# Output stores and x prefetch on the sync queue, and rescheduled group-norm statistics around the scan

A Trainium2 kernel in raw Bass, reviewed for correctness before it was run.

## The reference

~~~python
import numpy as np
import jax
import jax.numpy as jnp
def _softmax(x, axis=-1):
    return jax.nn.softmax(x, axis=axis)
def _gelu(x):
    return jax.nn.gelu(x, approximate=True)
def _silu(x):
    return jax.nn.silu(x)
def _sigmoid(x):
    return jax.nn.sigmoid(x)
def _layernorm(x, axis=-1, eps=1e-05):
    m = jnp.mean(x, axis=axis, keepdims=True)
    v = jnp.var(x, axis=axis, keepdims=True)
    return (x - m) / jnp.sqrt(v + eps)
def _scatter_add(tgt, idx, src, axis=0):
    return tgt.at[idx].add(src)
def _segment_sum(src, seg, n):
    return jax.ops.segment_sum(src, seg, n)
kernel_name = 'mk_conv_preact_d2_conv_nhwc128_r2_40e1d7'
def setup_inputs(seed: int=0):
    np.random.seed(seed)
    _w = jnp.asarray
    def _rec_inputs():
        import jax
        import jax.numpy as jnp
        _gk = jax.random.key(seed)
        x = -7.109e-05 + 0.9999 * jax.random.normal(jax.random.fold_in(_gk, 1), (16, 64, 128, 64), jnp.float32)
        return x
    x = _rec_inputs()
    def _L0_conv_setup():
        import jax, jax.numpy as jnp
        import numpy as np
        GAMMA = 4
        def _rel_indices(n):
            idx = jnp.arange(n, dtype=jnp.float32)
            d = idx[None, :] - idx[:, None]
            return jnp.stack([d, d * d], axis=-1)
        key = jax.random.key(seed)
        k1, k2, k3, k4 = jax.random.split(key, 4)
        b, w, n, c = (16, 64, 128, 64)
        x = jax.random.normal(k1, (b, w, n, c), dtype=jnp.float32)
        att_std = 0.01
        attention_centers = att_std * jax.random.normal(k2, (GAMMA, 1), dtype=jnp.float32)
        attention_spreads = 1.0 + att_std * jax.random.normal(k3, (GAMMA, 1), dtype=jnp.float32)
        token_proj_n_bias = 0.01 * jax.random.normal(k4, (1, n, 1), dtype=jnp.float32)
        return {'x': x, 'attention_centers': attention_centers, 'attention_spreads': attention_spreads, 'token_proj_n_bias': token_proj_n_bias}
    _L0_conv_all = _L0_conv_setup()
    _L0_conv_in = {k: v for k, v in _L0_conv_all.items() if k in ('attention_centers', 'attention_spreads', 'token_proj_n_bias')}
    del _L0_conv_all
    def _L1_conv_setup():
        import jax, jax.numpy as jnp
        import numpy as np
        B, H, W_DIM, C = (8, 64, 128, 64)
        K = 9
        def conv1d_same(y, W):
            return jax.lax.conv_general_dilated(y, W, window_strides=(1,), padding='SAME', dimension_numbers=('NWC', 'WIO', 'NWC'))
        key = jax.random.key(seed)
        kx, kw = jax.random.split(key)
        x = jax.random.normal(kx, (B, H, W_DIM, C), dtype=jnp.float32)
        W = jax.random.normal(kw, (K, C, C), dtype=jnp.float32) * 0.02
        return {'x': x, 'W': W}
    _L1_conv_all = _L1_conv_setup()
    _L1_conv_in = {k: v for k, v in _L1_conv_all.items() if k in ('W',)}
    del _L1_conv_all
    return {'x': x, 'L0_conv_attention_centers': _L0_conv_in['attention_centers'], 'L0_conv_attention_spreads': _L0_conv_in['attention_spreads'], 'L0_conv_token_proj_n_bias': _L0_conv_in['token_proj_n_bias'], 'L1_conv_W': _L1_conv_in['W']}
def reference(x, L0_conv_attention_centers, L0_conv_attention_spreads, L0_conv_token_proj_n_bias, L1_conv_W):
    import jax
    import jax.numpy as jnp
    def _L0_conv_ref(x, attention_centers, attention_spreads, token_proj_n_bias):
        import jax, jax.numpy as jnp
        import numpy as np
        GAMMA = 4
        def _rel_indices(n):
            idx = jnp.arange(n, dtype=jnp.float32)
            d = idx[None, :] - idx[:, None]
            return jnp.stack([d, d * d], axis=-1)
        b, w, n, c = x.shape
        s = attention_centers.shape[0]
        v = c // s
        pos_proj = -0.5 * jnp.concatenate([-2.0 * attention_centers * attention_spreads, attention_spreads], axis=-1)
        rel = _rel_indices(n)
        pos_score = jnp.einsum('mnd,sd->mns', rel, pos_proj)
        posmap = jax.nn.softmax(pos_score, axis=1)
        xr = x.reshape(b, w, n, v, s)
        out = jnp.einsum('mns,bwnvs->bwmvs', posmap, xr)
        out = out + token_proj_n_bias[None, :, :, :, None]
        return out.reshape(b, w, n, c)
    def _L1_conv_ref(x, W):
        import jax, jax.numpy as jnp
        import numpy as np
        B, H, W_DIM, C = (8, 64, 128, 64)
        K = 9
        def conv1d_same(y, W):
            return jax.lax.conv_general_dilated(y, W, window_strides=(1,), padding='SAME', dimension_numbers=('NWC', 'WIO', 'NWC'))
        rows = jnp.moveaxis(x, 1, 0)
        row0 = rows[0]
        def step(carry, row):
            new = row + jax.nn.relu(conv1d_same(carry, W))
            return (new, new)
        _, outs = jax.lax.scan(step, row0, rows[1:])
        out = jnp.concatenate([row0[None], outs], axis=0)
        return jnp.moveaxis(out, 0, 1)
    def _gn(v, G=32, eps=1e-05):
        B_, H_, W_, C_ = v.shape
        g = v.reshape(B_, H_, W_, G, C_ // G)
        m = jnp.mean(g, axis=(1, 2, 4), keepdims=True)
        s = jnp.var(g, axis=(1, 2, 4), keepdims=True)
        return ((g - m) / jnp.sqrt(s + eps)).reshape(v.shape)
    def _ln_c(v, eps=1e-06):
        m = jnp.mean(v, axis=-1, keepdims=True)
        s = jnp.var(v, axis=-1, keepdims=True)
        return (v - m) / jnp.sqrt(s + eps)
    def _ln_t(v, eps=1e-05):
        m = jnp.mean(v, axis=-1, keepdims=True)
        s = jnp.var(v, axis=-1, keepdims=True)
        return (v - m) / jnp.sqrt(s + eps)
    def _to_tokens(v):
        B_, H_, W_, C_ = v.shape
        return v.reshape(B_, H_ * W_, C_)
    def _from_tokens(t, like):
        return t.reshape(like.shape)
    x = x + _L0_conv_ref(_gn(x), L0_conv_attention_centers, L0_conv_attention_spreads, L0_conv_token_proj_n_bias)
    x = x + _L1_conv_ref(_gn(x), L1_conv_W)
    return x
_drawn_inputs = setup_inputs
def setup_inputs(seed=0):
    import zlib
    import numpy as np
    out = dict(_drawn_inputs(seed))
    spreads = {}
    factors = {'L0_conv_attention_centers': 8.0,
     'L0_conv_attention_spreads': 8.0,
     'L0_conv_token_proj_n_bias': 7.959}
    for name, (base, spread) in spreads.items():
        noise = np.random.default_rng([zlib.crc32(name.encode()), seed]).standard_normal(out[name].shape)
        drawn = base * np.exp(spread * noise) if base else spread * noise
        out[name] = jnp.asarray(drawn.astype(out[name].dtype))
    for name, factor in factors.items():
        out[name] = (out[name] * factor).astype(out[name].dtype)
    return out
~~~

## The kernel before

This version passed the check below.

Parts that the change does not touch are left out, as marked.

~~~python
import concourse.bass as bass
from concourse import mybir
from contextlib import ExitStack
def mix_and_scan_kernel(nc: bass.Bass, x: bass.AP, centers: bass.AP, spreads: bass.AP,
                        token_bias: bass.AP, conv_w: bass.AP, out: bass.AP):
    f32 = mybir.dt.float32
    f32r = mybir.dt.float32r
    i32 = mybir.dt.int32
    ALU = mybir.AluOpType
    ACT = mybir.ActivationFunctionType
    AX = mybir.AxisListType
    B, H, N, C = x.shape
    S = centers.shape[0]
    V = C // S
    K = conv_w.shape[0]
    PAD = (K - 1) // 2
    P = 128
    J = N // 2
    G = 32
    CG = C // G
    EPS = 1e-5
    D = PAD + 1
    EDGE = PAD // 2
    W = B // 2
    NS = 2
    WS = W // NS
    SW = WS * J
    STEPS = 8
    ITERS = H // STEPS
    CH = 4
    CR = H // CH
    CC = CR * C
    HR = CR // 2
    RG = 2
    GROUPS = STEPS // RG
    TU = 2 * CH
    HALF_COUNT = H // 2 * CG
    x_nat = x.rearrange("b h n c -> n b h c")
    out_pairs = out.rearrange("b h (j q) c -> b h j (q c)", q=2)
    with ExitStack() as ctx:
        def sb(name, shape, dt=f32):
            return ctx.enter_context(nc.sbuf_tensor(name, shape, dt))
        def pb(name):
            return ctx.enter_context(nc.psum_tensor(name, [P, 512], f32))
        def sem(name):
            return ctx.enter_context(nc.semaphore(name))
# ... lines 47 to 53 left out
        JP = J + 2 * EDGE
# ... lines 55 to 57 left out
        total = [sb(f"total{s}", [P, SW]) for s in range(NS)]
        staged = sb("staged", [P, 2, NS * SW])
        ident = sb("ident", [P, P])
        st1 = sb("st1", [P, 2, G, 3])
# ... lines 62 to 65 left out
        std1 = sb("std1", [P, G])
        guess1 = sb("guess1", [P, G])
        square1 = sb("square1", [P, G])
        ratio1 = sb("ratio1", [P, G])
        rstd1 = sb("rstd1", [P, G])
        rstd1_c = sb("rstd1_c", [P, 2, G, CG])
        mean_rstd = sb("mean_rstd", [P, 2, G, CG])
        shift1 = sb("shift1", [P, 2])
        st2 = sb("st2", [P, 2 * CH, 6])
        mv = sb("mv", [P, 2])
        dev_c = sb("dev_c", [P, 1])
        var_p = sb("var_p", [P, 1])
        var2 = sb("var2", [P, 1])
        rstd2 = sb("rstd2", [P, B])
        shift2 = sb("shift2", [P, B])
        bias_col = sb("bias_col", [P, 1])
        half_power = sb("half_power", [P, 1])
        inv256 = sb("inv256", [P, P])
        minus_avg = sb("minus_avg", [P, 1])
        group_avg = sb("group_avg", [P, 2, G, CG])
        w_raw = x1_paired[:, 0:D * P].rearrange("p (d m) -> p d m", d=D)
        at = D * P
        def scratch(n):
            nonlocal at
            at += n
# ... lines 91 to 130 left out
        setup_done = sem("setup_done")
        x_loaded = [[sem(f"x_loaded{e}_{c}") for c in range(CH)] for e in range(2)]
        stats1_done = sem("stats1_done")
        mean1_ps = sem("mean1_ps")
# ... lines 135 to 145 left out
        mean_rstd_ready = sem("mean_rstd_ready")
        shift1_in_ps = sem("shift1_in_ps")
        shift1_ready = sem("shift1_ready")
        xs_ready = sem("xs_ready")
        mix_done = [sem(f"mix_done{n}") for n in range(2)]
        x1_done = [sem(f"x1_done{n}") for n in range(2)]
        in_turned = sem("in_turned")
        in_kept = sem("in_kept")
        stats2_done = sem("stats2_done")
        mv_ready = sem("mv_ready")
        mean2_ps = sem("mean2_ps")
        dev_c_ready = sem("dev_c_ready")
        var_p_ready = sem("var_p_ready")
        var2_in_ps = sem("var2_in_ps")
        var2_ready = sem("var2_ready")
        rstd2_ready = sem("rstd2_ready")
        shift2_ready = sem("shift2_ready")
        rows_ready = sem("rows_ready")
        conv_done = [sem(f"conv_done{s}") for s in range(NS)]
        carry_ready = [sem(f"carry_ready{s}") for s in range(NS)]
        high_ready = [sem(f"high_ready{s}") for s in range(NS)]
        low_ready = [sem(f"low_ready{s}") for s in range(NS)]
        total_ready = [sem(f"total_ready{s}") for s in range(NS)]
        out_turned = sem("out_turned")
        out_staged = sem("out_staged")
        stored = [sem(f"stored{n}") for n in range(2)]
        def x1_unit(wave, b, c, u):
            if wave == 1:
                v = x1_paired[:, bass.ds(b * (H * J) + (c * CR + u * HR) * J, HR * J)]
                return v.rearrange("p (h j) -> p h j", j=J)
            v = x1_paired[:, :].rearrange("p (h w j) -> p h w j", w=W, j=J)
            v = v[:, c * CR + u * HR:c * CR + (u + 1) * HR, bass.ds(b, 1), :]
            return v.rearrange("p h w j -> p h (w j)")
        def x1_rows(wave, it, row, n, b0, nb):
            if wave == 0:
                v = x1_paired[:, bass.ds(it * (STEPS * W * J) + row * W * J, n * W * J)]
                return v.rearrange("p (h w j) -> p h w j", h=n, w=W)[:, :, b0:b0 + nb, :]
            v = x1_paired[:, :].rearrange("p (w h j) -> p h w j", w=W, j=J)
            return v[:, bass.ds(it * STEPS + row, n), b0:b0 + nb, :]
        def alone(eng, done):
            eng.wait_ge(done, 1)
        def held(eng, n):
            return n if isinstance(n, int) else eng.to_reg(n)
        def is_zero(n):
            return isinstance(n, int) and n == 0
        def is_last(it):
            return isinstance(it, int) and it == ITERS - 1
        block = ctx.enter_context(nc.Block())
        @block.sync
        def _(sp):
            def load_chunk(b, e, c):
                if not (isinstance(b, int) and b < 2):
                    turned = held(sp, TU * b - 2 * TU + 2 * c + 2)
                    alone(sp, w_zeroed)
                    sp.wait_ge(in_turned, turned)
                sp.dma_start(x_sb[:, e, c * CC:(c + 1) * CC].rearrange("n (h c) -> n h c", c=C),
                             x_nat[:, bass.ds(b, 1), c * CR:(c + 1) * CR, :].rearrange("n b h c -> n (b h) c")
                             ).then_inc(x_loaded[e][c], 16)
            for c in range(CH):
                load_chunk(0, 0, c)
            sp.wait_ge(w_zeroed, 1)
            for q in range(2):
                for o in range(2):
                    ds = [d for d in range(D) if 0 <= 2 * d + q - o < K]
                    k0 = 2 * ds[0] + q - o
                    sp.dma_start(w_raw[q * C:(q + 1) * C, ds[0]:ds[-1] + 1, o * C:(o + 1) * C],
                                 conv_w[k0:k0 + 2 * len(ds) - 1:2, :, :].rearrange("k c o -> c k o")
                                 ).then_inc(w_loaded, 16)
            for c in range(CH):
                load_chunk(1, 1, c)
            with sp.Fori(1, B // 2) as pair:
                for e in range(2):
                    for c in range(CH):
                        load_chunk(2 * pair + e, e, c)
        @block.gpsimd
        def _(pool):
            nc.gpsimd.memset(ident[:, :], 0.0).then_inc(pool_chain, 1)
            nc.gpsimd.memset(group_of, 0.0).then_inc(pool_chain, 1)
            pool.wait_ge(pool_chain, 2)
            nc.gpsimd.affine_select(out=ident[:, :], in_=ident[:, :], compare_op=ALU.not_equal, fill=1.0,
                                    base=0, pattern=[[-1, P]], channel_multiplier=1).then_inc(pool_consts, 1)
            n = 2
            for q in range(2):
                for e in range(CG):
                    nc.gpsimd.affine_select(out=group_of, in_=group_of, compare_op=ALU.not_equal,
                                            fill=1.0 / (2 * CG), base=-(q * C + e), pattern=[[-CG, G]],
                                            channel_multiplier=1).then_inc(pool_chain, 1)
# ... lines 233 to 239 left out
            def spread_rstd1(b):
                ready, read, own = held(pool, b + 1), held(pool, b), held(pool, 2 * b + 2)
                alone(pool, consts)
                pool.wait_ge(rstd1_ready, ready)
                if not is_zero(b):
                    pool.wait_ge(mean_rstd_ready, read)
                for q in range(2):
# ... lines 247 to 250 left out
            def scale_chunk(b, e, c):
                n = b * CH + c
                if not (isinstance(b, int) and n < 2):
                    for m in range(2):
                        pool.wait_ge(mix_done[m], n - 1)
                src = x_sb[:, e, c * CC:(c + 1) * CC].rearrange("p (h c) -> p h c", c=C)
                r = rstd1_c[:, 0, :, :].rearrange("p g e -> p (g e)").unsqueeze(1).to_broadcast([P, CR, C])
                nc.gpsimd.tensor_tensor(xs[:, c % 2, :].rearrange("p (h c) -> p h c", c=C), src, r,
                                        ALU.mult).then_inc(xs_ready, 1)
            def rstd2_of(b):
                pool.wait_ge(var2_ready, b + 1)
                nc.gpsimd.tensor_tensor(rstd2[:, bass.ds(b, 1)], var2[:, :], half_power[:, 0:1],
                                        ALU.pow).then_inc(rstd2_ready, 1)
            def prep(b, e, i, prev, more):
                if i == 5 and prev:
                    rstd2_of(b - 1)
                if i % 2 == 1 and i < STEPS - 1:
                    scale_chunk(b, e, (i + 1) // 2)
                if i == 6 and more:
                    spread_rstd1(b + 1)
                if i == 7 and more:
                    scale_chunk(b + 1, 1 - e, 0)
            def add_carry(wave, it, i, s):
                t = (it + wave * ITERS) * STEPS + i
                pool.wait_ge(carry_ready[s], t + 1)
                if not is_zero(t):
                    pool.wait_ge(out_turned, t)
                nc.gpsimd.tensor_tensor(total[s][:, :].rearrange("p (w j) -> p w j", w=WS),
                                        x1_rows(wave, it, i, 1, s * WS, WS)[:, 0, :, :],
                                        carry[s][:, :].rearrange("p (w j) -> p w j", w=WS),
                                        ALU.add).then_inc(total_ready[s], 1)
            def iteration(wave, it, b, e, prev, more):
                for i in range(STEPS):
                    for s in range(NS):
                        add_carry(wave, it, i, s)
                    if b is not None:
                        prep(b, e, i, prev, more)
            pool.wait_ge(consts, 1)
            spread_rstd1(0)
            scale_chunk(0, 0, 0)
            for e in range(2):
                for i in range(STEPS):
                    prep(e, e, i, e > 0, True)
            with pool.Fori(1, W // 2) as pair:
                for e in range(2):
                    for i in range(STEPS):
                        prep(2 * pair + e, e, i, True, True)
            rstd2_of(W - 1)
            for e in range(2):
                iteration(0, e, W + e, e, e > 0, True)
            with pool.Fori(1, ITERS // 2 - 1) as pair:
                for e in range(2):
                    iteration(0, 2 * pair + e, 2 * pair + (W + e), e, True, True)
            for e in range(2):
                iteration(0, ITERS - 2 + e, B - 2 + e, e, True, e == 0)
# ... lines 306 to 309 left out
        def _(act):
            act.dma_start(att_row[0:1, 0:S], centers.rearrange("s a -> a s")).then_inc(small_loaded, 16)
            act.dma_start(att_row[0:1, S:2 * S], spreads.rearrange("s a -> a s")).then_inc(small_loaded, 16)
            act.dma_start(bias_col[:, :], token_bias.rearrange("a n e -> n (a e)")).then_inc(small_loaded, 16)
            for s in range(S):
                act.wait_ge(score_ready, s + 1)
                nc.scalar.activation(prob[:, s, :], score[:, s, :], ACT.Exp, bias=neg_max[:, s:s + 1],
                                     accum_out=exp_sum[:, s:s + 1]).then_inc(prob_ready, 1)
            def std1_of(b):
                act.wait_ge(var1_ready, b + 1)
                nc.scalar.activation(std1[:, :], var1[:, :], ACT.Sqrt).then_inc(std1_ready, 1)
            def keep_in(b, e, wave, bw, c, u, free):
                n = b * CH + c
                act.wait_ge(shift1_ready, b + 1)
                half = held(act, 2 * n + u + 1)
                alone(act, setup_done)
                if free is not None:
                    for s in range(NS):
                        act.wait_ge(total_ready[s], free)
                act.wait_ge(in_turned, half)
                dst = x1_unit(wave, bw, c, u)
                for r in range(2):
                    src = ps_in[u][r * C:(r + 1) * C, :].rearrange("p (k j q) -> p q k j", k=HR // 2, q=2)
                    for q in range(2):
                        ins = nc.scalar.activation(dst[q * C:(q + 1) * C, r:HR:2, :], src[:, q, :, :],
                                                   ACT.Identity, bias=shift1[r * C:(r + 1) * C, e:e + 1])
                ins.then_inc(in_kept, 1)
            def prep(b, e, wave, bw, i, prev, it):
                if i < 3 and prev:
                    c, u = (i + 5) // 2, (i + 5) % 2
                    keep_in(b - 1, 1 - e, wave, bw - 1, c, u, None if it is None else (it - 1) * STEPS + 2 * c + 2)
                if i >= 3:
                    c, u = (i - 3) // 2, (i - 3) % 2
                    keep_in(b, e, wave, bw, c, u, None if it is None else it * STEPS + 2 * c + 2)
            def finish(b, e, wave, bw, free):
                for n in range(5, TU):
                    keep_in(b, e, wave, bw, n // 2, n % 2, free)
            def norm_rows(wave, it, g, w):
                t = (it + wave * ITERS) * STEPS + g * RG
                if not (isinstance(t, int) and t < 2 * RG):
                    used = held(act, t - RG)
                    alone(act, setup_done)
                    for s in range(NS):
                        act.wait_ge(carry_ready[s], used)
                b = wave * W + w
                nc.scalar.activation(rows[:, g % 2, :, w, :], x1_rows(wave, it, g * RG, RG, w, 1)[:, :, 0, :],
                                     ACT.Identity, scale=rstd2[:, b:b + 1],
                                     bias=shift2[:, b:b + 1]).then_inc(rows_ready, 1)
            def stage_out(t, buf):
                act.wait_ge(out_turned, t)
                if not (isinstance(t, int) and t <= 2):
                    act.wait_ge(stored[buf], (t - 1 - buf) * 16)
                nc.scalar.activation(staged[:, buf, :], ps_out[:, :], ACT.Copy).then_inc(out_staged, 1)
            def store_row(wave, h, t, buf):
                act.wait_ge(out_staged, t)
                src = staged[:, buf, :].rearrange("p (m f) -> p m f", f=P)
                for e in range(2):
                    dst = out_pairs[wave * W + e:(wave + 1) * W:2, bass.ds(h, 1), :, :]
                    act.dma_start(dst.rearrange("m h j f -> (h j) m f"),
                                  src[e * J:(e + 1) * J, :, :]).then_inc(stored[buf], 16)
            def iteration(wave, it, b, e, prev, more):
                first, last = is_zero(it), is_last(it)
                for i in range(STEPS):
                    t = (it + wave * ITERS) * STEPS + i
                    begins = first and i == 0
                    for s in range(NS):
                        if not (last and i == STEPS - 1):
                            act.wait_ge(carry_ready[s], t + 1)
                            nc.scalar.activation(carry_h[s][:, :, EDGE:EDGE + J],
                                                 carry[s][:, :].rearrange("p (w j) -> p w j", w=WS),
                                                 ACT.Copy).then_inc(high_ready[s], 1)
                        if s == 0 and not begins:
                            stage_out(t, (i + 1) % 2)
                        if s == 1 and not begins:
                            store_row(wave, it * STEPS + i - 1, t, (i + 1) % 2)
                        g = i // RG + 1
                        if not (last and g == GROUPS):
                            for k in range(2):
                                norm_rows(wave, it + g // GROUPS, g % GROUPS, (i % RG) * 2 * NS + 2 * s + k)
                        if s == 1 and i == 6 and more:
                            std1_of(b + 1)
                    if b is not None:
                        prep(b, e, 1, it, i, prev, it)
            def alone_prep(b, e, prev):
                for i in range(STEPS):
                    if i == 6:
                        std1_of(b + 1)
                    prep(b, e, 0, b, i, prev, None)
            act.wait_ge(setup_done, 1)
            std1_of(0)
            for e in range(2):
                alone_prep(e, e, e > 0)
            with act.Fori(1, W // 2) as pair:
                for e in range(2):
                    alone_prep(2 * pair + e, e, True)
            finish(W - 1, 1, 0, W - 1, None)
            act.wait_ge(shift2_ready, W)
            for w in range(W):
                norm_rows(0, 0, 0, w)
            for e in range(2):
                iteration(0, e, W + e, e, e > 0, True)
            with act.Fori(1, ITERS // 2 - 1) as pair:
                for e in range(2):
                    iteration(0, 2 * pair + e, 2 * pair + (W + e), e, True, True)
            for e in range(2):
                iteration(0, ITERS - 2 + e, B - 2 + e, e, True, e == 0)
            finish(B - 1, 1, 1, W - 1, H)
            stage_out(H, 1)
            store_row(0, H - 1, H, 1)
            act.wait_ge(shift2_ready, B)
            for w in range(W):
                norm_rows(1, 0, 0, w)
            iteration(1, 0, None, None, False, False)
            with act.Fori(1, ITERS - 1) as it:
                iteration(1, it, None, None, False, False)
            iteration(1, ITERS - 1, None, None, False, False)
            stage_out(2 * H, 1)
            store_row(1, H - 1, 2 * H, 1)
            for n in range(2):
                act.wait_ge(stored[n], 2 * H // 2 * 32)
        @block.vector
        def _(dve):
            nc.vector.memset(w_raw, 0.0).then_inc(w_zeroed, 1)
            nc.vector.memset(half_power[:, :], -0.5).then_inc(consts, 1)
            nc.vector.memset(ones_row, 1.0)
            nc.vector.memset(inv256[:, :], 1.0 / (2 * P))
            nc.vector.memset(minus_avg[:, :], -1.0 / P)
            for s in range(NS):
                nc.vector.memset(carry_h[s][:, :, :].bitcast(f32), 0.0).then_inc(high_ready[s], 1)
                nc.vector.memset(carry_l[s][:, :, :].bitcast(f32), 0.0).then_inc(low_ready[s], 1)
            def stats1(b, e, half, first, count):
                for c in (2 * half, 2 * half + 1):
# ... lines 442 to 453 left out
            nc.vector.tensor_tensor(proj_row[0:1, 0:S], att_row[0:1, 0:S], att_row[0:1, S:2 * S], ALU.mult)
            nc.vector.tensor_scalar(proj_row[0:1, S:2 * S], att_row[0:1, S:2 * S], -0.5, None,
                                    ALU.mult).then_inc(setup_dve, 1)
            nc.vector.tensor_copy(dist, dist_i).then_inc(setup_dve, 1)
# ... lines 458 to 462 left out
            for s in range(S):
                nc.vector.tensor_scalar(lin[:, s, :], dist, proj[:, s:s + 1], None, ALU.mult).then_inc(setup_dve, 1)
            dve.wait_ge(setup_dve, 4 + S)
            for s in range(S):
# ... lines 467 to 470 left out
            dve.wait_ge(setup_dve, 5 + 2 * S)
            nc.vector.tensor_scalar(neg_max, peak, -1.0, None, ALU.mult).then_inc(score_ready, S)
            dve.wait_ge(prob_ready, S)
            nc.vector.reciprocal(inv_sum, exp_sum).then_inc(setup_dve, 1)
# ... lines 475 to 501 left out
            def rstd1_of(b):
# ... lines 503 to 510 left out
                nc.vector.scalar_tensor_tensor(rstd1[:, :], ratio1[:, :], 1.5, guess1[:, :],
                                               ALU.add, ALU.mult).then_inc(rstd1_ready, 1)
            def mean_rstd1(b):
                dve.wait_ge(rstd1_c_ready, 2 * b + 2)
                nc.vector.tensor_tensor(mean_rstd[:, :, :, :], spread(mean1), rstd1_c[:, :, :, :],
                                        ALU.mult).then_inc(mean_rstd_ready, 1)
            def keep_shift1(b, e):
                dve.wait_ge(shift1_in_ps, b + 1)
                if not (isinstance(b, int) and b < 2):
                    dve.wait_ge(in_kept, TU * b - TU)
                nc.vector.tensor_copy(shift1[:, e:e + 1], shift1_ps).then_inc(shift1_ready, 1)
            def mix_to_x1(b, e, c, m):
                dve.wait_ge(mix_done[m], b * CH + c + 1)
                v = x_sb[:, e, c * CC:(c + 1) * CC].rearrange("p (n s) -> p s n", s=S)[:, 2 * m:2 * m + 2, :]
                nc.vector.scalar_tensor_tensor(v, ps_mix[m][:, :].rearrange("p (s n) -> p s n", s=2),
                                               bias_col[:, 0:1], v, ALU.add, ALU.add).then_inc(x1_done[m], 1)
            def stats2(b, wave, bw, c, u):
                if c == 0 and u == 0 and not is_zero(b):
                    dve.wait_ge(mv_ready, b)
                dve.wait_ge(in_kept, 2 * (b * CH + c) + u + 1)
                nc.vector.bn_stats(st2[:, 2 * c + u, :], x1_unit(wave, bw, c, u)).then_inc(stats2_done, 1)
            def moments2(b):
                seen = held(dve, TU * b + TU)
                alone(dve, consts)
                dve.wait_ge(stats2_done, seen)
                nc.vector.bn_aggr(mv[:, :], st2[:, :, :].rearrange("p n k -> p (n k)")).then_inc(mv_ready, 1)
            def deviations2(b):
                dve.wait_ge(mean2_ps, b + 1)
                nc.vector.tensor_tensor(dev_c[:, :], mv[:, 0:1], mean2, ALU.subtract).then_inc(dev_c_ready, 1)
                dve.wait_ge(dev_c_ready, b + 1)
                nc.vector.scalar_tensor_tensor(var_p[:, :], dev_c[:, :], dev_c[:, 0:1], mv[:, 1:2],
                                               ALU.mult, ALU.add).then_inc(var_p_ready, 1)
            def variance2(b):
                dve.wait_ge(var2_in_ps, b + 1)
                nc.vector.tensor_scalar(var2[:, :], var2_ps, EPS, None, ALU.add).then_inc(var2_ready, 1)
            def shift2_of(b):
                dve.wait_ge(rstd2_ready, b + 1)
                nc.vector.scalar_tensor_tensor(shift2[:, bass.ds(b, 1)], mean2, -1.0, rstd2[:, bass.ds(b, 1)],
                                               ALU.mult, ALU.mult).then_inc(shift2_ready, 1)
            def prep(b, e, wave, bw, i, gap, prev, more):
                if gap == 0 and (i > 0 or prev):
                    if i > 0:
                        mix_to_x1(b, e, (i - 1) // 2, (i - 1) % 2)
                    else:
                        mix_to_x1(b - 1, 1 - e, 3, 1)
                if i == 6 and gap == 0 and prev:
                    shift2_of(b - 1)
                if i == 6 and gap == 1 and more:
                    deviations1(b + 1)
                if i == 6 and gap == 3 and more:
                    variance1(b + 1)
                if i == 7 and gap == 0 and more:
                    rstd1_of(b + 1)
                if i == 7 and gap == 2 and more:
                    mean_rstd1(b + 1)
                if i == 7 and gap == 3 and more:
                    keep_shift1(b + 1, 1 - e)
                if gap == 1:
                    if i >= 4:
                        stats2(b, wave, bw, (i - 4) // 2, (i - 4) % 2)
                    elif prev:
                        stats2(b - 1, wave, bw - 1, (i + 4) // 2, (i + 4) % 2)
                if i == 3 and gap == 3 and prev:
                    moments2(b - 1)
                if i == 4 and gap == 3 and prev:
                    deviations2(b - 1)
                if i == 5 and gap == 3 and prev:
                    variance2(b - 1)
                if more and i < 4:
                    stats1(b + 1, 1 - e, 0, 4 * i + gap, 1)
                if more and 4 <= i < 6:
                    stats1(b + 1, 1 - e, 1, 8 * (i - 4) + 2 * gap, 2)
            def finish(b, e, wave, bw):
                mix_to_x1(b, e, 3, 1)
                for n in range(4, TU):
                    stats2(b, wave, bw, n // 2, n % 2)
                moments2(b)
                deviations2(b)
                variance2(b)
                shift2_of(b)
            def iteration(wave, it, b, e, prev, more):
                last = is_last(it)
                for i in range(STEPS):
                    t = (it + wave * ITERS) * STEPS + i
                    for s in range(NS):
                        dve.wait_ge(conv_done[s], t + 1)
                        if i % RG == 0:
                            dve.wait_ge(rows_ready, W // RG * t + W)
                        if not is_zero(t):
                            dve.wait_ge(total_ready[s], t)
                        nc.vector.scalar_tensor_tensor(
                            carry[s][:, :], ps_conv[s][:, 0:SW], 0.0,
                            rows[:, (i // RG) % 2, i % RG, s * WS:(s + 1) * WS, :].rearrange("p w j -> p (w j)"),
                            ALU.max, ALU.add).then_inc(carry_ready[s], 1)
                        if b is not None:
                            prep(b, e, 1, it, i, 2 * s, prev, more)
                        if not (last and i == STEPS - 1):
                            dve.wait_ge(high_ready[s], t + 2)
                            nc.vector.tensor_tensor(carry_l[s][:, :, EDGE:EDGE + J],
# ... lines 610 to 612 left out
                        if b is not None:
                            prep(b, e, 1, it, i, 2 * s + 1, prev, more)
            def alone_prep(b, e, prev):
                for i in range(STEPS):
                    for gap in range(4):
# ... lines 618 to 644 left out
        def _(pe):
            pe.wait_ge(setup_dve, 1)
            nc.tensor.matmul(ps_small[:, 0:2 * S], ones_row[0:1, :], proj_row[0:1, :],
                             start=True, stop=True).then_inc(proj_ps, 1)
            pe.wait_ge(posmap_ready, S)
            pe.wait_ge(pool_consts, 1)
            for s in range(S):
                ins = nc.tensor.transpose(ps_in[0][:, s * P:(s + 1) * P], posmap[:, s, :], ident[:, :])
            ins.then_inc(posmap_t, 1)
            pe.wait_ge(setup_done, 1)
            def average(ps, weights, srcs, done):
                for n, v in enumerate(srcs):
                    ins = nc.tensor.matmul(ps, weights, v, start=(n == 0), stop=(n == len(srcs) - 1))
                ins.then_inc(done, 1)
            def mix_bank(b, c, m):
                n = b * CH + c
                pe.wait_ge(xs_ready, n + 1)
                if not is_zero(n):
                    pe.wait_ge(x1_done[m], n)
                for s in (2 * m, 2 * m + 1):
                    ins = nc.tensor.matmul(ps_mix[m][:, (s % 2) * CR * V:(s % 2 + 1) * CR * V],
                                           mix[:, s, :], xs[:, c % 2, s:CC:S], start=True, stop=True)
                ins.then_inc(mix_done[m], 1)
            def turn_in(b, e, c, u):
                n = b * CH + c
                for m in range(2):
                    pe.wait_ge(x1_done[m], n + 1)
                if not is_zero(n):
                    pe.wait_ge(in_kept, 2 * n - 1 + u)
                for k in range(HR // 2):
                    at = c * CC + (u * HR + 2 * k) * C
                    ins = nc.tensor.transpose(ps_in[u][:, k * P:(k + 1) * P], x_sb[:, e, at:at + P], ident[:, :])
                ins.then_inc(in_turned, 1)
            def mean1_of(b):
                pe.wait_ge(stats1_done, b + 1)
                average(mean1, inv256[:, :], [st1[:, half, :, 1] for half in range(2)], mean1_ps)
            def var1_of(b):
                pe.wait_ge(m2_ready, b + 1)
                average(var1_ps, inv256[:, :], [m2[:, half, :] for half in range(2)], var1_in_ps)
            def shift1_of(b):
                pe.wait_ge(mean_rstd_ready, b + 1)
                average(shift1_ps, mean_rstd[:, :, :, :].rearrange("p q g e -> p (q g e)"),
                        [minus_avg[:, :]], shift1_in_ps)
            def mean2_of(b):
                pe.wait_ge(mv_ready, b + 1)
                average(mean2, group_avg[:, :, :, :].rearrange("p q g e -> p (q g e)"), [mv[:, 0:1]], mean2_ps)
            def var2_of(b):
                pe.wait_ge(var_p_ready, b + 1)
                average(var2_ps, group_avg[:, :, :, :].rearrange("p q g e -> p (q g e)"), [var_p[:, :]], var2_in_ps)
            def prep(b, e, i, after, prev, more):
                if after == 0:
                    if i == 4 and prev:
                        mean2_of(b - 1)
                    if i == 6 and more:
                        if not is_zero(b):
                            pe.wait_ge(shift2_ready, b)
                        mean1_of(b + 1)
                    if i < 3 and prev:
                        turn_in(b - 1, 1 - e, (i + 5) // 2, (i + 5) % 2)
                    if i >= 3:
                        turn_in(b, e, (i - 3) // 2, (i - 3) % 2)
                else:
                    if i == 4 and prev:
                        var2_of(b - 1)
                    if i == 6 and more:
                        var1_of(b + 1)
                    mix_bank(b, i // 2, i % 2)
                    if i == 7 and more:
                        shift1_of(b + 1)
            def finish(b, e):
                for n in range(5, TU):
                    turn_in(b, e, n // 2, n % 2)
                mean2_of(b)
                var2_of(b)
            def turn_out(t):
                if not (isinstance(t, int) and t <= 1):
                    pe.wait_ge(out_staged, t - 1)
                for s in range(NS):
                    pe.wait_ge(total_ready[s], t)
                    for m in range(WS // 2):
                        ins = nc.tensor.transpose(ps_out[:, s * SW + m * P:s * SW + (m + 1) * P],
                                                  total[s][:, m * P:(m + 1) * P], ident[:, :])
                ins.then_inc(out_turned, 1)
            def convolve(t, s):
                pe.wait_ge(high_ready[s], t + 1)
                for w in (wh, wl):
                    for d in range(D):
                        nc.tensor.matmul(ps_conv[s][:, 0:SW], w[:, d, :], carry_h[s][:, :, d:d + J],
                                         start=(w is wh and d == 0), stop=False)
                pe.wait_ge(low_ready[s], t + 1)
                for d in range(D):
                    ins = nc.tensor.matmul(ps_conv[s][:, 0:SW], wh[:, d, :], carry_l[s][:, :, d:d + J],
                                           start=False, stop=(d == D - 1))
                ins.then_inc(conv_done[s], 1)
            def iteration(wave, it, b, e, prev, more):
                for i in range(STEPS):
                    t = (it + wave * ITERS) * STEPS + i
                    for s in range(NS):
                        convolve(t, s)
                        if s == 0 and not (i == 0 and is_zero(it)):
                            turn_out(t)
                        if b is not None:
                            prep(b, e, i, s, prev, more)
            def alone_prep(b, e, prev):
                for i in range(STEPS):
                    for after in range(2):
# ... lines 751 to 773 left out
_INS = ['x', 'L0_conv_attention_centers', 'L0_conv_attention_spreads', 'L0_conv_token_proj_n_bias', 'L1_conv_W']
_OUTS = [((16, 64, 128, 64), 'float32')]
def kernel(**inputs):
# ... lines 777 to 782 left out
    for name in _INS:
        a = _np.ascontiguousarray(inputs[name])
        arrays[f"in_{name}_dram"] = a
        args.append(nc.dram_tensor(f"in_{name}_dram", a.shape, _mybir.dt.from_np(a.dtype), kind="ExternalInput").ap())
    for i, (shape, dtype) in enumerate(_OUTS):
        dt = _mybir.dt.from_np(_np.dtype(dtype))
        args.append(nc.dram_tensor(f"out_{i}_dram", shape, dt, kind="ExternalOutput").ap())
# ... lines 790 to 793 left out
~~~

## The change

The change moves the output row stores off the scalar engine onto the sync engine and threads the remaining x chunk loads between them, so the scalar engine only stages rows. It also spreads the group-norm steps over more slots of each eight-step unit: the first norm's shift moves into the start of the next unit, and the second norm's mean, variance and rstd get one slot each. The second mean is copied to `mean2_kept` in SBUF, so the small PSUM bank can be reused before `shift2_of` runs.

~~~diff
--- before.py
+++ after.py
@@ -74,8 +74,9 @@
         st2 = sb("st2", [P, 2 * CH, 6])
         mv = sb("mv", [P, 2])
         dev_c = sb("dev_c", [P, 1])
         var_p = sb("var_p", [P, 1])
+        mean2_kept = sb("mean2_kept", [P, 1])
         var2 = sb("var2", [P, 1])
         rstd2 = sb("rstd2", [P, B])
         shift2 = sb("shift2", [P, B])
         bias_col = sb("bias_col", [P, 1])
@@ -154,8 +155,9 @@
         stats2_done = sem("stats2_done")
         mv_ready = sem("mv_ready")
         mean2_ps = sem("mean2_ps")
         dev_c_ready = sem("dev_c_ready")
+        mean2_kept_ready = sem("mean2_kept_ready")
         var_p_ready = sem("var_p_ready")
         var2_in_ps = sem("var2_in_ps")
         var2_ready = sem("var2_ready")
         rstd2_ready = sem("rstd2_ready")
@@ -212,12 +214,45 @@
                                  conv_w[k0:k0 + 2 * len(ds) - 1:2, :, :].rearrange("k c o -> c k o")
                                  ).then_inc(w_loaded, 16)
             for c in range(CH):
                 load_chunk(1, 1, c)
-            with sp.Fori(1, B // 2) as pair:
+            with sp.Fori(1, W // 2) as pair:
                 for e in range(2):
                     for c in range(CH):
                         load_chunk(2 * pair + e, e, c)
+            for n in range(CH + 2):
+                load_chunk(W + n // CH, n // CH, n % CH)
+            def store_row(wave, h, t, buf):
+                staged_rows = held(sp, t)
+                alone(sp, w_zeroed)
+                sp.wait_ge(out_staged, staged_rows)
+                src = staged[:, buf, :].rearrange("p (m f) -> p m f", f=P)
+                for e in range(2):
+                    dst = out_pairs[wave * W + e:(wave + 1) * W:2, bass.ds(h, 1), :, :]
+                    sp.dma_start(dst.rearrange("m h j f -> (h j) m f"),
+                                 src[e * J:(e + 1) * J, :, :]).then_inc(stored[buf], 16)
+            def iteration(wave, it, b, e, more):
+                for i in range(STEPS):
+                    if not (is_zero(it) and i == 0):
+                        store_row(wave, it * STEPS + i - 1, (it + wave * ITERS) * STEPS + i, (i + 1) % 2)
+                    if i in (0, 2) and more >= 1:
+                        load_chunk(b + 1, 1 - e, 2 + i // 2)
+                    if i in (4, 6) and more >= 2:
+                        load_chunk(b + 2, e, (i - 4) // 2)
+            for e in range(2):
+                iteration(0, e, W + e, e, 2)
+            with sp.Fori(1, ITERS // 2 - 1) as pair:
+                for e in range(2):
+                    iteration(0, 2 * pair + e, 2 * pair + (W + e), e, 2)
+            for e in range(2):
+                iteration(0, ITERS - 2 + e, B - 2 + e, e, 1 - e)
+            store_row(0, H - 1, H, 1)
+            iteration(1, 0, None, None, 0)
+            with sp.Fori(1, ITERS) as it:
+                iteration(1, it, None, None, 0)
+            store_row(1, H - 1, 2 * H, 1)
+            for n in range(2):
+                sp.wait_ge(stored[n], 2 * H // 2 * 32)
         @block.gpsimd
         def _(pool):
             nc.gpsimd.memset(ident[:, :], 0.0).then_inc(pool_chain, 1)
             nc.gpsimd.memset(group_of, 0.0).then_inc(pool_chain, 1)
@@ -261,15 +296,14 @@
                 pool.wait_ge(var2_ready, b + 1)
                 nc.gpsimd.tensor_tensor(rstd2[:, bass.ds(b, 1)], var2[:, :], half_power[:, 0:1],
                                         ALU.pow).then_inc(rstd2_ready, 1)
             def prep(b, e, i, prev, more):
-                if i == 5 and prev:
-                    rstd2_of(b - 1)
                 if i % 2 == 1 and i < STEPS - 1:
                     scale_chunk(b, e, (i + 1) // 2)
-                if i == 6 and more:
+                if i == 6 and prev:
+                    rstd2_of(b - 1)
+                if i == 7 and more:
                     spread_rstd1(b + 1)
-                if i == 7 and more:
                     scale_chunk(b + 1, 1 - e, 0)
             def add_carry(wave, it, i, s):
                 t = (it + wave * ITERS) * STEPS + i
                 pool.wait_ge(carry_ready[s], t + 1)
@@ -359,15 +393,8 @@
                 act.wait_ge(out_turned, t)
                 if not (isinstance(t, int) and t <= 2):
                     act.wait_ge(stored[buf], (t - 1 - buf) * 16)
                 nc.scalar.activation(staged[:, buf, :], ps_out[:, :], ACT.Copy).then_inc(out_staged, 1)
-            def store_row(wave, h, t, buf):
-                act.wait_ge(out_staged, t)
-                src = staged[:, buf, :].rearrange("p (m f) -> p m f", f=P)
-                for e in range(2):
-                    dst = out_pairs[wave * W + e:(wave + 1) * W:2, bass.ds(h, 1), :, :]
-                    act.dma_start(dst.rearrange("m h j f -> (h j) m f"),
-                                  src[e * J:(e + 1) * J, :, :]).then_inc(stored[buf], 16)
             def iteration(wave, it, b, e, prev, more):
                 first, last = is_zero(it), is_last(it)
                 for i in range(STEPS):
                     t = (it + wave * ITERS) * STEPS + i
@@ -379,10 +406,8 @@
                                                  carry[s][:, :].rearrange("p (w j) -> p w j", w=WS),
                                                  ACT.Copy).then_inc(high_ready[s], 1)
                         if s == 0 and not begins:
                             stage_out(t, (i + 1) % 2)
-                        if s == 1 and not begins:
-                            store_row(wave, it * STEPS + i - 1, t, (i + 1) % 2)
                         g = i // RG + 1
                         if not (last and g == GROUPS):
                             for k in range(2):
                                 norm_rows(wave, it + g // GROUPS, g % GROUPS, (i % RG) * 2 * NS + 2 * s + k)
@@ -414,20 +439,16 @@
             for e in range(2):
                 iteration(0, ITERS - 2 + e, B - 2 + e, e, True, e == 0)
             finish(B - 1, 1, 1, W - 1, H)
             stage_out(H, 1)
-            store_row(0, H - 1, H, 1)
             act.wait_ge(shift2_ready, B)
             for w in range(W):
                 norm_rows(1, 0, 0, w)
             iteration(1, 0, None, None, False, False)
             with act.Fori(1, ITERS - 1) as it:
                 iteration(1, it, None, None, False, False)
             iteration(1, ITERS - 1, None, None, False, False)
             stage_out(2 * H, 1)
-            store_row(1, H - 1, 2 * H, 1)
-            for n in range(2):
-                act.wait_ge(stored[n], 2 * H // 2 * 32)
         @block.vector
         def _(dve):
             nc.vector.memset(w_raw, 0.0).then_inc(w_zeroed, 1)
             nc.vector.memset(half_power[:, :], -0.5).then_inc(consts, 1)
@@ -536,47 +557,49 @@
                 nc.vector.bn_aggr(mv[:, :], st2[:, :, :].rearrange("p n k -> p (n k)")).then_inc(mv_ready, 1)
             def deviations2(b):
                 dve.wait_ge(mean2_ps, b + 1)
                 nc.vector.tensor_tensor(dev_c[:, :], mv[:, 0:1], mean2, ALU.subtract).then_inc(dev_c_ready, 1)
+                nc.vector.tensor_copy(mean2_kept[:, :], mean2).then_inc(mean2_kept_ready, 1)
                 dve.wait_ge(dev_c_ready, b + 1)
                 nc.vector.scalar_tensor_tensor(var_p[:, :], dev_c[:, :], dev_c[:, 0:1], mv[:, 1:2],
                                                ALU.mult, ALU.add).then_inc(var_p_ready, 1)
             def variance2(b):
                 dve.wait_ge(var2_in_ps, b + 1)
                 nc.vector.tensor_scalar(var2[:, :], var2_ps, EPS, None, ALU.add).then_inc(var2_ready, 1)
             def shift2_of(b):
                 dve.wait_ge(rstd2_ready, b + 1)
-                nc.vector.scalar_tensor_tensor(shift2[:, bass.ds(b, 1)], mean2, -1.0, rstd2[:, bass.ds(b, 1)],
+                dve.wait_ge(mean2_kept_ready, b + 1)
+                nc.vector.scalar_tensor_tensor(shift2[:, bass.ds(b, 1)], mean2_kept[:, :], -1.0, rstd2[:, bass.ds(b, 1)],
                                                ALU.mult, ALU.mult).then_inc(shift2_ready, 1)
             def prep(b, e, wave, bw, i, gap, prev, more):
                 if gap == 0 and (i > 0 or prev):
                     if i > 0:
                         mix_to_x1(b, e, (i - 1) // 2, (i - 1) % 2)
                     else:
                         mix_to_x1(b - 1, 1 - e, 3, 1)
                 if i == 6 and gap == 0 and prev:
+                    variance2(b - 1)
+                if i == 7 and gap == 2 and prev:
                     shift2_of(b - 1)
-                if i == 6 and gap == 1 and more:
+                if i == 6 and gap == 2 and more:
                     deviations1(b + 1)
                 if i == 6 and gap == 3 and more:
                     variance1(b + 1)
-                if i == 7 and gap == 0 and more:
+                if i == 7 and gap == 1 and more:
                     rstd1_of(b + 1)
-                if i == 7 and gap == 2 and more:
-                    mean_rstd1(b + 1)
-                if i == 7 and gap == 3 and more:
-                    keep_shift1(b + 1, 1 - e)
+                if i == 0 and gap == 0 and not is_zero(b):
+                    mean_rstd1(b)
+                if i == 1 and gap == 0 and not is_zero(b):
+                    keep_shift1(b, e)
                 if gap == 1:
                     if i >= 4:
                         stats2(b, wave, bw, (i - 4) // 2, (i - 4) % 2)
                     elif prev:
                         stats2(b - 1, wave, bw - 1, (i + 4) // 2, (i + 4) % 2)
                 if i == 3 and gap == 3 and prev:
                     moments2(b - 1)
-                if i == 4 and gap == 3 and prev:
+                if i == 5 and gap == 1 and prev:
                     deviations2(b - 1)
-                if i == 5 and gap == 3 and prev:
-                    variance2(b - 1)
                 if more and i < 4:
                     stats1(b + 1, 1 - e, 0, 4 * i + gap, 1)
                 if more and 4 <= i < 6:
                     stats1(b + 1, 1 - e, 1, 8 * (i - 4) + 2 * gap, 2)
@@ -692,26 +715,26 @@
                 pe.wait_ge(var_p_ready, b + 1)
                 average(var2_ps, group_avg[:, :, :, :].rearrange("p q g e -> p (q g e)"), [var_p[:, :]], var2_in_ps)
             def prep(b, e, i, after, prev, more):
                 if after == 0:
-                    if i == 4 and prev:
-                        mean2_of(b - 1)
                     if i == 6 and more:
-                        if not is_zero(b):
-                            pe.wait_ge(shift2_ready, b)
+                        if prev:
+                            pe.wait_ge(var2_ready, b)
                         mean1_of(b + 1)
                     if i < 3 and prev:
                         turn_in(b - 1, 1 - e, (i + 5) // 2, (i + 5) % 2)
                     if i >= 3:
                         turn_in(b, e, (i - 3) // 2, (i - 3) % 2)
                 else:
+                    mix_bank(b, i // 2, i % 2)
+                    if i == 0 and not is_zero(b):
+                        shift1_of(b)
                     if i == 4 and prev:
+                        mean2_of(b - 1)
+                    if i == 5 and prev:
                         var2_of(b - 1)
                     if i == 6 and more:
                         var1_of(b + 1)
-                    mix_bank(b, i // 2, i % 2)
-                    if i == 7 and more:
-                        shift1_of(b + 1)
             def finish(b, e):
                 for n in range(5, TU):
                     turn_in(b, e, n // 2, n % 2)
                 mean2_of(b)
~~~

## The check

The check is the build for the chip, then a run in the instruction-level simulator with its race detector on. The run must end, and the outputs must be finite and agree with the reference within bounds. The ways it can end:

A. it passes
B. a data race: two accesses to the same memory (SBUF, PSUM or DRAM) that nothing orders, a PSUM bank conflict among them
C. a semaphore race: a wait that different increments can meet, or an increment or clear that is not ordered with a wait and can change what the wait sees
D. deadlock or hang: instructions wait on each other for ever, whether the build finds the cycle, the simulator stops, or the run times out
E. NaN or inf turns up in an output or on the way
F. wrong values: finite, but they differ from the reference by more than the check allows
G. a read of memory that was never written or still holds another tile's data, or an access out of bounds
H. the build refuses the kernel: no space, an operand or instruction that the hardware rules do not allow, or a check of the builder such as low-precision accumulation
I. the chip stops the program with an error

## The review, before the run

Notation: (b, i, gap) is a DVE slot; (b, i, a0/a1) is a PE slot.

**Small PSUM bank, PE writes against DVE reads (greatest risk).**
- (b,0,a1) `shift1_of(b)` waits for `mean_rstd_ready` b+1, which DVE raises after reading `mean1` at (b,0,0). `keep_shift1(b)` at (b,1,0) waits for `shift1_in_ps`.
- (b,4,a1) `mean2_of(b-1)` waits for `mv_ready` b. DVE raises it at (b,3,3), after `keep_shift1(b)`.
- (b,5,a1) `var2_of(b-1)` waits for `var_p_ready`. The `mean2_kept` copy precedes that instruction in DVE order, so its PSUM read is over.
- (b,6,a0) `mean1_of(b+1)` waits for `var2_ready` b, raised by `variance2(b-1)` at (b,6,0). `shift2_of` no longer reads PSUM, so dropping the `shift2_ready` wait is sound.
- (b,6,a1) `var1_of(b+1)` waits for `m2_ready`, raised in `deviations1` at (b,6,2).
- `prev` is false for b=0 and b=8, so the `var2_ready` wait is absent. `stats1_done` b+2 still covers it: its last increment, near (b,5,3), follows `keep_shift1(b)` and, for b=8, also `finish(7)`.

**Wave boundary (least trusted).** `mean1` of image 8 now stays in PSUM across `finish(7)`, where PE writes `mean2` and `var2_ps`. `mean_rstd1(8)` reads it only at (8,0,0). `start=True` clears bits and not data, so this is safe if the columns are disjoint. Their definitions are not shown, but the bank has 512 columns and needs about 70.

**Counts.** `mean_rstd1`, `shift1_of` and `keep_shift1` run for b=1..15 in `prep`, guarded by `not is_zero(b)`. Image 0 remains in the unchanged setup. `deviations2` runs once per image, so `mean2_kept_ready` b+1 is exact.

**SBUF reuse.**
- `mean2_kept`: its read is ordered by `mean2_kept_ready`. The next overwrite follows a `mv_ready` to `mean2_ps` round trip, so the earlier read is done.
- `shift1[:, e]`: the wait for `in_kept` 8b−8 covers image b−2.
- `rstd1_c`: `spread_rstd1(b+1)` waits for `mean_rstd_ready` b+1. `scale_chunk(b,·,3)` is ordered through mix, `mix_done` and `rstd1_ready`.
- `var2`: `shift2_of(b-1)` waits for Pool's read before `variance2(b)` overwrites it.

**Stores.** SP waits for `out_staged` t, then issues two DMAs of 16. ACT waits for `stored[buf]` at `(t - 1 - buf) * 16`: t=3 gives 32, t=4 gives 32, t=5 gives 64. Each is every increment issued so far on that buffer. The final count is 64 rows × 32 = 2048, which is the SP tail wait. The skipped (it=0, i=0) store of wave 1 is covered by `store_row(0, H - 1, H, 1)`.

**Loads.** The alone loop takes b=2..7, then the six chunks are image 8 and chunks 0–1 of image 9. Iterations b=8..14 load chunks 2–3 of b+1; b=8..13 load chunks 0–1 of b+2. All 16 images load once, with the parity of `e` correct.

**Deadlock.**
- SP at i=0 and 2 needs PE (b,0,a0) and (b,2,a0). At i=4 and 6 it needs PE (b,4,a0) and (b,6,a0).
- Each store is issued before the load of the same step, and ACT needs only the store of step i−2. ACT and PE can therefore always reach the turn SP awaits.
- DVE needs chunks 2–3 of b+1 at i=4, loaded at i=0 and 2.
- DVE (6,2) waits on PE (6,a0), which waits on DVE (6,0). DVE (6,3) waits on PE (6,a1), which waits on DVE (6,2).
- DVE (7,1) waits on ACT's `std1_of`. DVE (7,2) waits on Pool step 6. DVE (b+1,0,0) waits on Pool step 7, which needs DVE (7,1). Every edge points back.

**Build and numerics.** There is one more semaphore and 4 bytes per partition. The moved DMA descriptor is unchanged, and SP may issue it. Dynamic indices stay in range (b+2 ≤ 15). The arithmetic is unchanged, with `mean2` copied in fp32.

Chances: A 87%, B 4%, C 1%, D 3%, E 0.5%, F 2%, G 0.5%, H 1.5%, I 0.5%.

Forecast: A

## The result

The version passed the check.

## Which parts matter

Each of these was run through the same check:

- the change without its part at lines 216 to 271 (from `with sp.Fori(1, B // 2) as pair:`) of the kernel before: deadlocked ("DeadlockException: Deadlock detected! / simulate(): machine quiescent with 7 timeline(s) still parked — deadlock: /   core 0 I-11685: parked on SemWait { wait: SyncWait { sync_type: semaphore, id: 143, ant_name: Some("in_turned"), wait_mode: sem_ge_reg, wait_value: None, wait_reg: Some("SP_tmp_74") }, receive_overhead_ns: 0 }")
- the change without its part at lines 363 to 418 (from `def store_row(wave, h, t, buf):`) of the kernel before: failed with a data race ("RaceCondition: Single-core race (core 0) / WRITE(out_0_dram) without proper synchronization with prior op WRITE(out_0_dram) that updates stored0 to 16, but this WRITE only waited on stored0 >= 0. Both are SDMA packets (numbered per (queue, engine) ring, over the whole run, in the order their producers registered them): prior is packets on HWDGE queue of SP (qSPDynamicHW) engines 0,1,2,3,4,5,6,7,8,9,10,11,12,13,14,15 (#43 on engine 0); current is packets on HWDGE queue of Activation (qActDynamicHW) engines 0,1,2,3,4,5,6,7,8,9,10,11,12,13,14,15 (#3 on engi")

## Why

The version passed, so the task is to say what keeps each risky place in order. Two leave-out runs bear on the store move. None isolates the changed DVE and PE lines, so those points rest on reading the code.

**Each row must be stored once.** On SP, `store_row` waits for `sp.wait_ge(out_staged, staged_rows)` and then raises `stored[buf]` by 32 per row. ACT's `stage_out(t)` waits for `(t - 1 - buf) * 16`. That gives 32 at t=3, 32 at t=4 and 64 at t=5, which is every increment issued so far on that buffer. The tail wait is `2 * H // 2 * 32` = 2048, that is 64 rows of 32.

With the part at lines 363 to 418 left out, ACT stores rows again while SP stores them too. The detector reported two unordered writes of `out_0_dram`. The prior one is on SP's queue and raises `stored0` to 16, the first DMA on buffer 0. The current one is on the Activation queue.

**Somebody must issue them.** The other run restored SP's old load loop and Pool's old order and removed SP's stores, so nothing raised `stored`. In code order, the waiter is `sp.wait_ge(in_turned, turned)` in `load_chunk`. PE raises `in_turned` in `turn_in`, which in each scan step comes after `turn_out`. `turn_out` waits for `out_staged` from ACT's `stage_out`.

ACT cannot pass `stage_out(3)`, which needs `stored[0]` at 32. PE is then held at `turn_out(4)`, which needs `out_staged` 3, and `in_turned` can reach at most 64 + 1 = 65. Chunk 0 of image 10 needs 8·10 − 16 + 2 = 66. The message shows SP parked on `in_turned`. The image and the other six parked timelines are inferred.

By the same count, keeping `B // 2` as the loop bound and placing the stores after that loop would also deadlock (not run). SP would wait at image 10 before its first store.

**Loads between stores.** Each step's store comes before its load. The loads at i=0, 2, 4 and 6 need PE's turns in those same steps, `turn_in` units 5 and 7 of image b−1 and units 1 and 3 of image b. For b=8, units 5 and 7 of image 7 are turned earlier, in `finish(7)`. On the way to each turn inside the scan, the staging that PE waits for is that of the step before, and the stores that ACT waits for are two rows back, which SP has already issued.

**Small PSUM bank.** PE writes and DVE reads alternate:
- `mean_rstd_ready` comes before `shift1_of(b)`, and `keep_shift1(b)` follows `shift1_in_ps`.
- `mv_ready` comes before `mean2_of(b - 1)`, and `var_p_ready`, raised after the `mean2_kept` copy, comes before `var2_of(b - 1)`.
- `pe.wait_ge(var2_ready, b)` comes before `mean1_of(b + 1)`. Where `prev` is false, the last `stats1` slot, (b,5,3), follows `keep_shift1(b)`.

Where `prev` is true, without PE's wait on `var2_ready` nothing printed would order `mean1_of(b + 1)` after the read of the same bank by `variance2(b - 1)` at (b,6,0) (not run).

**The wave boundary.** `mean1` of image 8 is now read after `finish(7)` has written `mean2` and `var2_ps`. The Trainium skill, on its page "PSUM — Partial Sum Buffer", states that a group's first matmul clears written-bits over the bank and leaves unwritten data alone. The group that made `mean1` is finished by then, so its data stays if the columns are disjoint. Their definitions are left out above, and the pass agrees with their being disjoint.

**Not settled.** No run separates Pool's reorder from SP's stores. No run shows that `mean2_kept` was needed. By reading, `shift2_of` at (7,2) falls between `var1_of`, whose result `variance1` has waited for, and `shift1_of` of the next image, so, if the columns are disjoint, a direct read of `mean2` might also have been right (not run). No timing is shown.

## On a chip

The pass does not show whether moving the stores to SP saves time on a chip. The Trainium skill, page "DMA: Bandwidth & Descriptors", states that DMAs from all issuing engines share the same 16 engines, so the move adds no DMA bandwidth. What ACT can gain is the issue time and the wait on `out_staged` that it no longer makes before each store. No chip run is shown.

## The review in hindsight

The forecast was right. The runs bear on two of its steps.

The first was the store accounting: "t=3 gives 32, t=4 gives 32, t=5 gives 64", matched to the 2048 at the tail. The second was the deadlock walk: "Each store is issued before the load of the same step, and ACT needs only the store of step i−2." Both leave-out runs fall on this ground. With no stores the machine came to rest with SP on `in_turned`, and with stores on both engines `out_0_dram` raced.

The review also found the new lifetime of `mean1` across `finish(7)` and named it the least trusted place, with the condition it depends on. The column count of about 70 was an estimate over lines left out above, and it was worded as such.

One argument was right and leaves one point open: "`shift2_of` no longer reads PSUM, so dropping the `shift2_ready` wait is sound." Whether the copy was needed is not shown: by reading, the slot order also keeps PE's writes away from (7,2), so a direct read might have served if the columns are disjoint (not run).

## What to carry to other kernels

When DMAs move from one engine's queue to another, check that the old issuer is fully gone and the new one is fully there: here stores on both queues raced on the output, and stores on neither left the machine deadlocked. When the new queue also carries loads that wait on progress, write the stores and loads in one order and count, step by step, that no load waits for work that needs a store placed after it. When a value stays longer in a shared PSUM bank, list every write to that bank in the longer span, across the phase boundary too.
